# A change to a kernel

A Trainium2 kernel in raw Bass. Each change is traced through the code before it is run; then its result is given, and at the end why.

## The inputs

From the reference program:

~~~python
kernel_name = 'mk_gnn_ffn_d2_gnn_r8_d41df2'
~~~

The reference program's inputs, by name, type and shape:

~~~text
x: float32 [6250, 256]
src: int32 [100000]
dst: int32 [100000]
edge_weight: float32 [100000]
L0_gnn_W0: float32 [256, 256]
L0_gnn_as0: float32 [4, 64]
L0_gnn_ad0: float32 [4, 64]
L0_gnn_b0: float32 [256]
L0_gnn_W1: float32 [256, 256]
L0_gnn_as1: float32 [4, 64]
L0_gnn_ad1: float32 [4, 64]
L0_gnn_b1: float32 [256]
L0_gnn_W2: float32 [256, 256]
L0_gnn_as2: float32 [4, 64]
L0_gnn_ad2: float32 [4, 64]
L0_gnn_b2: float32 [256]
L0_ffn_Wr: float32 [256, 8]
L0_ffn_W1s: float32 [256, 1024]
L0_ffn_b1s: float32 [1024]
L0_ffn_W2s: float32 [1024, 256]
L0_ffn_b2s: float32 [256]
L0_ffn_W1p: float32 [8, 256, 1024]
L0_ffn_b1p: float32 [8, 1024]
L0_ffn_W2p: float32 [8, 1024, 256]
L0_ffn_b2p: float32 [8, 256]
L1_gnn_W1: float32 [256, 256]
L1_gnn_b1: float32 [256]
L1_gnn_W2: float32 [256, 256]
L1_gnn_b2: float32 [256]
L1_ffn_sW1: float32 [256, 256]
L1_ffn_sb1: float32 [256]
L1_ffn_sW2: float32 [256, 128]
L1_ffn_sb2: float32 [128]
L1_ffn_sW3: float32 [128, 256]
L1_ffn_sb3: float32 [256]
L1_ffn_eW1: float32 [4, 256, 128]
L1_ffn_eb1: float32 [4, 128]
L1_ffn_eW2: float32 [4, 128, 64]
L1_ffn_eb2: float32 [4, 64]
L1_ffn_eW3: float32 [4, 64, 256]
L1_ffn_eb3: float32 [4, 256]
L1_ffn_gW: float32 [256, 4]
L1_ffn_gb: float32 [4]
~~~

## The kernel

This version passes the check below. Parts that the changes do not touch are left out, as marked.

~~~python
from contextlib import ExitStack
import numpy as np
import concourse.bass as bass
from concourse import mybir
F32 = mybir.dt.float32
I32 = mybir.dt.int32
U32 = mybir.dt.uint32
BF16 = mybir.dt.bfloat16
ALU = mybir.AluOpType
ACT = mybir.ActivationFunctionType
AX = mybir.AxisListType
P = 128
D = 256
NN = 6250
NE = 100000
NT = -(-NN // P)
NP = NT * P
EC = -(-NE // P)
EP = EC * P
H = 4
# ... lines 21 to 29 left out
GP = 7
GB = W * GP
NG = -(-EC // GB)
# ... lines 33 to 38 left out
SLOTS = 2 * GB
# ... lines 40 to 44 left out
AW = D + 2 * H
HB = H * GB
TB = NG * GB
UT = 7
NB = NT // UT
CH = UT * P // 2
assert UT * NB == NT and CH <= 512
E0, F0 = 8, 1024
E1 = 4
# ... lines 54 to 61 left out
    def stage(self):
        return Stage(self)
# ... lines 64 to 66 left out
        self.kit, self.sems = kit, []
    def sb(self, name, shape, dt=F32):
        self.kit.n += 1
        return self.enter_context(self.kit.nc.sbuf_tensor(f"{name}_{self.kit.n}", shape, dt))
    def ps(self, name, shape, dt=F32):
        self.kit.n += 1
        n = int(np.prod(shape[1:]))
        whole = self.enter_context(self.kit.nc.psum_tensor(f"{name}_{self.kit.n}", [P, -(-n // 512) * 512], dt))
        view = whole[0:shape[0], 0:n]
        if len(shape) == 2:
            return view
        names = "abcd"[:len(shape) - 1]
        return view.rearrange(f"p ({' '.join(names)}) -> p {' '.join(names)}", **dict(zip(names, shape[1:])))
    def sem(self, name):
        self.kit.n += 1
        if not self.sems:
            self.callback(self.zero_sems)
        s = self.kit.nc.alloc_semaphore(f"{name}_{self.kit.n}")
        self.sems.append(s)
        return s
    def pool_sem(self, name):
        self.kit.n += 1
        return self.kit.nc.alloc_semaphore(f"{name}_{self.kit.n}")
# ... lines 90 to 93 left out
            def _(pool):
                for s in self.sems:
                    pool.sem_clear(s)
# ... lines 97 to 100 left out
        self.eng, self.sem, self.n = eng, sem, 0
# ... lines 102 to 115 left out
            def _(pool):
                nc.gpsimd.memset(c.ident[:, :], 0.0).then_inc(zeroed, 1)
                nc.gpsimd.memset(c.ones[:, :], 1.0).then_inc(made, 1)
                pool.wait_ge(zeroed, 1)
                nc.gpsimd.affine_select(out=c.ident[:, :], in_=c.ident[:, :], compare_op=ALU.not_equal,
                                        fill=1.0, base=0, pattern=[[-1, P]], channel_multiplier=1
                                        ).then_inc(made, 1)
                nc.gpsimd.iota(iota_i[:, :], pattern=[[1, P + 1]], base=0, channel_multiplier=0
                               ).then_inc(counted, 1)
            @block.vector
            def _(dve):
                dve.wait_ge(counted, 1)
                nc.vector.tensor_copy(c.iota[:, :], iota_i[:, :]).then_inc(made, 1)
def step_tables(nc, kit, c, a):
    with kit.stage() as st:
        sb, ps, sem = st.sb, st.ps, st.sem
# ... lines 132 to 136 left out
        junk = sb("junk", [P, EC])
# ... lines 138 to 174 left out
        table = sem("table")
# ... lines 176 to 179 left out
        fetched = st.pool_sem("fetched")
# ... lines 181 to 183 left out
        turned = sem("turned")
        kept = sem("kept")
# ... lines 186 to 216 left out
            def _(pool):
                nc.gpsimd.iota(gnum_i[:, :], pattern=[[P, GC]], base=0, channel_multiplier=1).then_inc(numbered, 1)
                nc.gpsimd.iota(c.far_i[:, :], pattern=[[0, P]], base=FAR, channel_multiplier=0).then_inc(numbered, 1)
                nc.gpsimd.memset(zsp[:, :], 0.0).then_inc(numbered, 1)
                pool.wait_ge(asked, 1)
                pool.wait_ge(table, 2 * 16)
                pool.indirect_dma_start(found_i[:, :], None, c.t_dst,
                                        bass.IndirectOffsetOnAxis(ap=sought_i[:, 0:1], axis=0)).then_inc(answered, 16)
                pool.wait_ge(chosen, 1)
                for k in range(GC):
                    at = bass.IndirectOffsetOnAxis(ap=te_i[:, k:k + 1], axis=0)
                    pool.indirect_dma_start(rows_d[:, k, :], None, c.t_dst, at).then_inc(fetched, 16)
# ... lines 229 to 336 left out
            def _(act):
                act.wait_ge(ends_put, 1)
                for j in range(2):
                    nc.scalar.activation(c.last[:, j * (EC // 2):(j + 1) * (EC // 2)], plast[:, j, 0:EC // 2], ACT.Copy
                                         ).then_inc(ends_kept, 1)
# ... lines 342 to 368 left out
def norm_stage(nc, kit, c, a, X, add, outs, want, route=None):
    project, turn = want == "project", want != "rows"
    with kit.stage() as st:
        sb, ps, sem = st.sb, st.ps, st.sem
# ... lines 373 to 380 left out
        pT = [ps(f"pT{k}", [P, 2, P]) for k in range(2)] if turn else None
# ... lines 382 to 385 left out
        normed = sem("normed")
        turned = sem("turned")
        kept = sem("kept")
        rowed = sem("rowed")
        stored = sem("stored")
        passed = [sem(f"passed{k}") for k in range(4)]
        if project:
            xt = sb("xt", [P, UT, 2, P])
            hs = sb("hs", [P, UT, D + 2 * H])
            pH = [ps(f"pH{k}", [P, D + 2 * H]) for k in range(2)]
            prod = sem("prod")
            hkept = sem("hkept")
# ... lines 398 to 422 left out
                def _(pool):
                    with pool.Fori(0, NB) as i:
                        pool.wait_ge(read, i + 1)
                        pool.sem_inc(passed[3], 1)
                        pool.dma_start(xin[:, ds((i & 1) * UT, UT), :], a["x"][ds(i * (UT * P), UT * P), :].rearrange(
                            "(k p) d -> p k d", p=P)).then_inc(loaded, 16)
                        pool.wait_ge(loaded, (i + 1) * 16)
                        pool.sem_inc(passed[3], 1)
            if want in ("rows", "both"):
                @block.sync
                def _(sp):
                    with sp.Fori(0, NB) as i:
                        if want == "rows":
                            sp.wait_ge(normed, (i + 1) * UT)
                        else:
                            sp.wait_ge(rowed, i + 2)
                        sp.dma_start(outs["rows"][ds(i * (UT * P), UT * P), :].rearrange("(k p) d -> p k d", p=P),
                                     outs["rows_sb"][:, ds(i * UT, UT), :]).then_inc(stored, 16)
                    sp.wait_ge(stored, 16 * NB)
            elif project:
                @block.sync
                def _(sp):
                    for k in range(UT):
                        sp.sem_inc(hstored[k], 16)
                    with sp.Fori(0, NB) as i:
                        for k in range(UT):
                            sp.wait_ge(hkept, i * UT + (k + 1 + UT))
                            r = ds((i * UT + k) * P, P)
                            sp.dma_start(outs["rows"][r, :], hs[:, k, 0:RW]).then_inc(hstored[k], 16)
                    for k in range(UT):
                        sp.wait_ge(hstored[k], 16 * NB + 16)
# ... lines 454 to 510 left out
                def root(i):
                    act.wait_ge(varied, i + 2)
                    nc.scalar.activation(std[:, :, :], mv[:, :, 1:2], ACT.Sqrt, bias=eps[:, :]).then_inc(rooted, 1)
# ... lines 514 to 568 left out
                                    nc.tensor.matmul(logits[:, m, :], outs["sbuf"][:, h, m * P:(m + 1) * P], wr[:, h, :],
                                                     start=(h == 0), stop=(h == 1))
# ... lines 571 to 590 left out
def block_tables(nc, kit, c, a):
    L = len(c.wps)
    with kit.stage() as st:
        sb, ps, sem = st.sb, st.ps, st.sem
# ... lines 595 to 598 left out
        turned = sb("turned", [NG, 2, HB])
        pt = ps("pt", [NG, 2, HB])
        filled, stored, cuts, loaded = sem("filled"), sem("stored"), sem("cuts"), sem("loaded")
        reduced, put, kept, bounced = sem("reduced"), sem("put"), sem("kept"), sem("bounced")
# ... lines 603 to 607 left out
        clear, w_turned, w_kept, prod, done = sem("clear"), sem("w_turned"), sem("w_kept"), sem("prod"), sem("done")
# ... lines 609 to 619 left out
        with nc.Block() as block:
            @block.sync
            def _(sp):
# ... lines 623 to 628 left out
                for k in range(2):
                    at = c.pens[k:k + 1, :].rearrange("o (m e) -> o m e", m=NG)
# ... lines 631 to 656 left out
            def _(pool):
                for i in range(NB):
                    pool.wait_ge(asked, i + 1)
                    for t in range(i * UT, (i + 1) * UT):
                        pool.indirect_dma_start(found_i[:, t, :], None, c.t_dst,
                                                bass.IndirectOffsetOnAxis(ap=block_i[:, t:t + 1], axis=0)
                                                ).then_inc(answered[i], 16)
# ... lines 664 to 738 left out
def attention_pass(nc, kit, c, table, accs):
    OWN = -(-EC * H // AW)
    with kit.stage() as st:
        sb, ps, sem = st.sb, st.ps, st.sem
        rows = sb("rows", [P, SLOTS, AW])
# ... lines 744 to 767 left out
        turned, ended, rowed, rkept, carried = sem("turned"), sem("ended"), sem("rowed"), sem("rkept"), sem("carried")
# ... lines 769 to 781 left out
        weighed, cleared, summed, kept = sem("weighed"), sem("cleared"), sem("summed"), sem("kept")
        differed, scaled = sem("differed"), sem("scaled")
        passed = [sem(f"passed{k}") for k in range(4)]
        LINKS = 13
        def tiles_of(eng, m):
            low = eng.value_load(c.units[0:1, 0, ds(m)], min_val=0, max_val=NT - 1)
# ... lines 788 to 791 left out
        with nc.Block() as block:
# ... lines 793 to 828 left out
            def _(dve):
# ... lines 830 to 865 left out
                done = ch.n
# ... lines 867 to 871 left out
                def differ(tile):
                    v.tensor_copy(both[:, 0, :], old[:, D:AW])
                    linked(v.tensor_copy(both[:, 1:2, :], accs[:, ds(tile), D:AW]))
                    linked(v.tensor_scalar(gone[:, :, :], both[:, :, 0:H], 0.5, -BIG, ALU.is_lt, ALU.mult))
                    linked(v.tensor_tensor(gone[:, :, :], gone[:, :, :], both[:, :, H:2 * H], ALU.add))
                    linked(v.tensor_tensor(peak[:, :], gone[:, 0, :], gone[:, 1, :], ALU.max))
                    v.tensor_tensor(gone[:, :, :], gone[:, :, :], peak[:, :].rearrange("p (o h) -> p o h", o=1)
                                    .to_broadcast([P, 2, H]), ALU.subtract).then_inc(differed, 1)
                def scale_sums(tile):
                    t = accs[:, ds(tile), :]
                    v.tensor_tensor(by_head(t[:, :, 0:D]), by_head(t[:, :, 0:D]), wide(scale[:, 1:2, :]), ALU.mult)
                    v.tensor_tensor(t[:, :, D:RW], t[:, :, D:RW], scale[:, 1:2, :], ALU.mult)
# ... lines 884 to 892 left out
                def weigh(h, l):
                    r = rows[:, h * GB + l * W:h * GB + l * W + W, 0:D].rearrange("p s (h f) -> p s h f", h=H)
                    w = pw[:, 0, :, l * W:l * W + W].rearrange("p h (s o) -> p s h o", o=1)
                    v.tensor_tensor(r, r, w.to_broadcast([P, W, H, HD]), ALU.mult).then_inc(weighed, 1)
                def hots(q):
                    for j in range(2):
                        dve.wait_ge(stepped, q * 2 + (j + 1))
                        v.tensor_tensor(hot[j][:, :, :],
                                        lanes[:, :, :].to_broadcast([P, 2, P]),
                                        c.drel[:, ds(q * W + j * 2, 2)].rearrange("p (k o) -> p k o", o=1)
                                        .to_broadcast([P, 2, P]), ALU.is_equal).then_inc(hot_made, 1)
# ... lines 904 to 908 left out
                with dve.Fori(0, NG // 2) as i:
                    for h in range(2):
                        m = i * 2 + h
                        base = m * LINKS + done
                        count[0] = 0
                        before = dve.snap(low_at, min_val=0, max_val=NT - 1)
                        low = dve.snap(high_at, min_val=0, max_val=NT - 1)
                        pen = flat(c.penT[:, 0, ds(m), :])
                        for k, n in enumerate((HALF, GB - HALF)):
                            dve.wait_ge(landed[h][k], (i + 1) * (16 * n))
# ... lines 919 to 926 stand in the diff
                        linked(v.scalar_tensor_tensor(out=x[:, :], in0=x[:, :], scalar=SLOPE, in1=x[:, :],
                                                      op0=ALU.mult, op1=ALU.max))
# ... lines 929 to 941 stand in the diff
                        linked(v.tensor_tensor_scan(up[:, :], pen, x[:, :], carry[:, 0:1], ALU.add, ALU.max))
                        linked(v.tensor_tensor_scan(top[:, ::-1], shut[:, ::-1], up[:, ::-1], carry[:, 1:2],
                                                    ALU.add, ALU.max))
                        v.tensor_tensor(less[:, :], x[:, :], top[:, :], ALU.subtract).then_inc(lowered, 1)
                        v.scalar_tensor_tensor(out=first[:, :], in0=pen, scalar=0.0, in1=top[:, :],
# ... lines 947 to 952 stand in the diff
                        weigh(h, 0)
                        v.tensor_copy(ix[:, h, :], c.idx[:, ds((m + 2) * GB, GB)]).then_inc(index_put, 1)
                        high = dve.value_load(c.units[0:1, 0, ds(m + 1)], min_val=0, max_val=NT - 1)
# ... lines 956 to 962 stand in the diff
                        dve.reg_mov(low_at, low)
                        dve.reg_mov(high_at, high)
                        assert count[0] == LINKS
                base = NG * LINKS + done
                count[0] = 0
                last = dve.value_load(c.units[0:1, 0, NG - 1:NG], min_val=0, max_val=NT - 1)
                dve.wait_ge(kept, NU + 2)
                differ(last)
                dve.wait_ge(scaled, NG + 1)
                scale_sums(last)
# ... lines 973 to 975 left out
            def _(act):
                with act.Fori(0, NG) as m:
                    low, high = tiles_of(act, m)
                    act.wait_ge(differed, m + 1)
                    nc.scalar.activation(scale[:, :, :], gone[:, :, :], ACT.Exp).then_inc(scaled, 1)
# ... lines 981 to 983 left out
                    with act.Fori(low, high) as n:
                        u = m + n
                        act.wait_ge(summed, u + 1)
                        nc.scalar.activation(accs[:, ds(n), :].rearrange("p o d -> p (o d)"),
                                             acc[:, ds(u & 1), 0:AW].rearrange("p o d -> p (o d)"), ACT.Copy
                                             ).then_inc(kept, 1)
                act.wait_ge(differed, NG + 1)
                nc.scalar.activation(scale[:, :, :], gone[:, :, :], ACT.Exp).then_inc(scaled, 1)
            @block.tensor
            def _(pe):
# ... lines 994 to 998 left out
                nc.tensor.transpose(pflag, flag[:, :], c.ident[:, :]).then_inc(rows_in, 1)
# ... lines 1000 to 1048 left out
def edge_pass(nc, kit, c, table, accs):
    with kit.stage() as st:
        sb, ps, sem = st.sb, st.ps, st.sem
        rows = sb("rows", [P, SLOTS, D])
# ... lines 1053 to 1064 left out
        copied = sem("copied")
# ... lines 1066 to 1068 left out
        kept = sem("kept")
        passed = [sem(f"passed{k}") for k in range(4)]
        def tiles_of(eng, m):
            low = eng.value_load(c.units[0:1, 0, ds(m)], min_val=0, max_val=NT - 1)
            high = eng.value_load(c.units[0:1, 0, ds(m + 1)], min_val=0, max_val=NT - 1)
            return low, high + 1
        with nc.Block() as block:
# ... lines 1076 to 1097 left out
            def _(dve):
# ... lines 1099 to 1111 left out
                def hots(q):
                    for j in range(2):
                        dve.wait_ge(stepped, q * 2 + (j + 1))
                        v.tensor_tensor(hot[j][:, :, :],
                                        lanes[:, :, :].to_broadcast([P, 2, P]),
                                        c.drel[:, ds(q * W + j * 2, 2)].rearrange("p (k o) -> p k o", o=1)
                                        .to_broadcast([P, 2, P]), ALU.is_equal).then_inc(hot_made, 1)
# ... lines 1119 to 1122 left out
                with dve.Fori(0, NG // 2) as i:
                    for h in range(2):
                        m = i * 2 + h
                        before = dve.snap(low_at, min_val=0, max_val=NT - 1)
                        low = dve.snap(high_at, min_val=0, max_val=NT - 1)
# ... lines 1128 to 1151 left out
            def _(act):
                with act.Fori(0, NG) as m:
                    low, high = tiles_of(act, m)
                    act.wait_ge(saved, m + 1)
                    with act.Fori(low, high) as n:
                        u = m + n
                        act.wait_ge(summed, u + 1)
                        nc.scalar.activation(accs[:, ds(n), 0:D].rearrange("p o d -> p (o d)"),
                                             acc[:, ds(u & 1), 0:D].rearrange("p o d -> p (o d)"), ACT.Copy
                                             ).then_inc(kept, 1)
# ... lines 1162 to 1193 left out
def attention_end(nc, kit, c, table, accs, outs):
    project = "sbuf" not in outs
    with kit.stage() as st:
        sb, ps, sem = st.sb, st.ps, st.sem
# ... lines 1198 to 1201 left out
        fin = sb("fin", [P, UT, D])
        xt = sb("xt", [P, UT, 2, P])
        hs = sb("hs", [P, UT, D + 2 * H])
        pT = [ps(f"pT{k}", [P, 2, P]) for k in range(2)]
        pH = [ps(f"pH{k}", [P, D + 2 * H]) for k in range(2)]
        loaded = [sem(f"loaded{i}") for i in range(NB)]
        stored = [sem(f"stored{k}") for k in range(UT)]
        own, fin_made, turned = sem("own"), sem("fin_made"), sem("turned")
        differed, exped = sem("differed"), sem("exped")
        kept, prod, hkept = sem("kept"), sem("prod"), sem("hkept")
# ... lines 1212 to 1215 left out
        with nc.Block() as block:
            if project:
                @block.gpsimd
                def _(pool):
                    for t in range(NT):
                        pool.wait_ge(hkept, t + 1 + UT)
                        first_terms(pool, c, t).then_inc(spread, 16)
                    pool.wait_ge(spread, 16 * NT)
            @block.vector
            def _(dve):
# ... lines 1226 to 1246 left out
                for i in range(NB):
# ... lines 1248 to 1260 left out
                    for k in range(UT):
                        t = slice(i * UT + k, i * UT + k + 1)
                        bias = c.gbias[:, :].rearrange("p (o d) -> p o d", o=1)
# ... lines 1264 to 1267 left out
                            v.tensor_tensor(outs["sbuf"][:, t, :], accs[:, t, 0:D], bias, ALU.add).then_inc(fin_made, 1)
            if not project:
                @block.sync
                def _(sp):
                    for i in range(NB):
                        sp.dma_start(own_row[:, i * UT:(i + 1) * UT, :], table[i * (UT * P):(i + 1) * (UT * P), 0:D]
                                     .rearrange("(k p) d -> p k d", p=P)).then_inc(loaded[i], 16)
                    for i in range(NB):
                        sp.wait_ge(loaded[i], 16)
                @block.scalar
                def _(act):
                    act.wait_ge(differed, 1)
                    nc.scalar.activation(part[:, :, :, :], gone[:, :, :, :], ACT.Exp).then_inc(exped, 1)
            if project:
# ... lines 1282 to 1305 left out
                def _(act):
                    act.wait_ge(differed, 1)
                    nc.scalar.activation(part[:, :, :, :], gone[:, :, :, :], ACT.Exp).then_inc(exped, 1)
                    act.sem_inc(kept, UT)
                    act.sem_inc(hkept, UT)
                    with act.Fori(0, NB) as i:
                        for k in range(UT + 1):
                            if k < UT:
                                act.wait_ge(turned, i * UT + (k + 1 + UT))
                                act.wait_ge(prod, i * UT + (k + 1))
                                act.sem_inc(passed[2], 1)
                                nc.scalar.activation(xt[:, k, :, :], pT[k % 2][:, :, :], ACT.Copy).then_inc(kept, 1)
                            if k:
                                m = k - 1
                                act.wait_ge(prod, i * UT + (m + 1 + UT))
                                act.wait_ge(stored[m], i * 16 + 16)
                                act.sem_inc(passed[2], 1)
                                nc.scalar.activation(hs[:, m, :], pH[m % 2][:, :], ACT.Copy)
                                nc.scalar.activation(c.logit[:, ds(i * UT + m), :].rearrange("p o d -> p (o d)"),
                                                     pH[m % 2][:, D:D + 2 * H], ACT.Copy).then_inc(hkept, 1)
                @block.sync
                def _(sp):
                    for i in range(NB):
                        sp.dma_start(own_row[:, i * UT:(i + 1) * UT, :], table[i * (UT * P):(i + 1) * (UT * P), 0:D]
                                     .rearrange("(k p) d -> p k d", p=P)).then_inc(loaded[i], 16)
                    for k in range(UT):
                        sp.sem_inc(stored[k], 16)
                    with sp.Fori(0, NB) as i:
                        for k in range(UT):
                            sp.wait_ge(hkept, i * UT + (k + 1 + UT))
                            r = ds((i * UT + k) * P, P)
                            sp.dma_start(outs["rows"][r, :], hs[:, k, 0:RW]).then_inc(stored[k], 16)
                    for k in range(UT):
                        sp.wait_ge(stored[k], 16 * NB + 16)
def mix_end(nc, kit, c, acc, table, outs):
# ... lines 1341 to 1354 stand in the diff
                for i in range(NB):
# ... lines 1356 to 1361 stand in the diff
                v = nc.vector
                dve.sem_inc(hkept, UT)
                dve.sem_inc(made, UT)
                for t in range(NT + 2):
                    if t < NT:
                        k = t % UT
                        if not k:
                            dve.wait_ge(emb_in, (t // UT + 1) * 16)
                        dve.wait_ge(turned, t + 1)
                        v.scalar_tensor_tensor(out=fin[:, k, :], in0=outs["sbuf"][:, t, :], scalar=1.0,
                                               in1=acc(slice(t, t + 1)).rearrange("p o d -> p (o d)"),
                                               op0=ALU.add, op1=ALU.mult).then_inc(fin_made, 1)
                    if t > 1:
                        m = t - 2
# ... lines 1376 to 1382 stand in the diff
            @block.tensor
            def _(pe):
                pe.sem_inc(turned, UT)
                for t in range(NT + 1):
                    k = t % UT
                    if t < NT:
# ... lines 1389 to 1407 stand in the diff
                act.sem_inc(kept, UT)
                act.sem_inc(squared, 1)
                for t in range(NT + 2):
                    if t < NT:
                        act.wait_ge(turned, UT + t + 1)
                        if t >= UT:
                            act.wait_ge(prod, t - UT + 1)
                        nc.scalar.activation(xt[:, t % UT, :, :], pT[t % 2][:, :, :], ACT.Copy).then_inc(kept, 1)
                    if t > 1:
# ... lines 1417 to 1419 left out
                        nc.scalar.activation(squares[:, :], outs["sbuf"][:, m, :], ACT.Square,
                                             accum_out=outs["sumsq"][:, m:m + 1]).then_inc(squared, 1)
def router(nc, kit, c, pG, E, gbias, at_f, w1, w2, gate):
    with kit.stage() as st:
        sb, ps, sem = st.sb, st.ps, st.sem
        logits = sb("logits", [P, NT, 8])
        best = sb("best", [P, NT, 8])
        at = sb("at", [P, NT, 8], U32)
# ... lines 1428 to 1480 left out
            def _(act):
                act.wait_ge(asked, 1)
                nc.scalar.activation(ex[:, :, :], ex[:, :, :], ACT.Exp).then_inc(given, 1)
                act.wait_ge(asked, 2)
                nc.scalar.activation(dd[:, :, :], dd[:, :, :], ACT.Exp).then_inc(given, 1)
                if gbias is not None:
                    act.wait_ge(asked, 3)
                    nc.scalar.activation(w2[:, :, :], w2[:, :, :], ACT.Exp).then_inc(given, 1)
def assign_slots(nc, kit, c, pick, slot_i, group_i):
    with kit.stage() as st:
        sb, ps, sem = st.sb, st.ps, st.sem
        row_i, row = sb("row_i", [P, 1], I32), sb("row", [P, 1])
        before = sb("before", [P, P])
# ... lines 1494 to 1506 left out
        with nc.Block() as block:
            @block.gpsimd
            def _(pool):
                nc.gpsimd.iota(row_i[:, :], pattern=[[0, 1]], base=0, channel_multiplier=1).then_inc(numbered, 1)
            @block.tensor
            def _(pe):
                pe.wait_ge(ready, 1)
                nc.tensor.matmul(pre[:, :], before[:, :], tot[:, :], start=True, stop=True)
                nc.tensor.matmul(cnt[:, :], c.ones[:, :], tot[:, :], start=True, stop=True).then_inc(summed, 1)
            @block.vector
            def _(dve):
# ... lines 1518 to 1534 left out
                v.tensor_scalar(before[:, :], c.iota[:, 0:P], row[:, :], None, ALU.is_gt).then_inc(ready, 1)
# ... lines 1536 to 1545 left out
                ch.link(v.tensor_tensor(rank[:, :, :], rank[:, :, :], base[:, :, :].to_broadcast([P, NT, E0]), ALU.add))
                for j in range(2):
                    ch.link(v.tensor_tensor(hit[j][:, :, :], hit[j][:, :, :], rank[:, :, :], ALU.mult))
                    ch.link(v.tensor_reduce(slot[:, :, j], hit[j][:, :, :], AX.X, ALU.add))
                ch.link(v.tensor_copy(slot_i[:, :, :], slot[:, :, :]))
def experts_gelu(nc, kit, c, a, rows, slot_i, gates, group_i, slots_in, X, hT, room):
    with kit.stage() as st:
        sb, ps, sem = st.sb, st.ps, st.sem
        w1 = [sb(f"w1{b}", [P, 2, F0]) for b in range(2)]
        w2 = [sb(f"w2{b}", [P, FT0, D]) for b in range(2)]
        b1 = [sb(f"b1{b}", [P, FT0]) for b in range(2)]
# ... lines 1557 to 1563 stand in the diff
        zero = room[:, 1024:1024 + D]
        spare_i = sb("spare_i", [P, SLOTS], I32)
        node_i = sb("node_i", [P, NT], I32)
# ... lines 1567 to 1569 left out
        w_loaded = [st.pool_sem(f"w_loaded{b}") for b in range(2)]
        put = st.pool_sem("put")
# ... lines 1572 to 1580 left out
        kind_put, stored = st.pool_sem("kind_put"), st.pool_sem("stored")
        done = sem("done")
# ... lines 1583 to 1591 left out
        def load_weights(pool, e, b):
            for to, fr in ((w1[b][:, :, :], a["W1all"][e, :, :].rearrange("o (k p) f -> p (o k) f", p=P)),
# ... lines 1594 to 1596 left out
                pool.dma_start(to, fr).then_inc(w_loaded[b], 16)
        with nc.Block() as block:
# ... lines 1599 to 1642 left out
            def _(sp):
                def load(g):
# ... lines 1645 to 1647 left out
                    for a in range(P // 32):
                        to = xg[a * 32:a * 32 + 32, :, :].rearrange("i k (u j) -> i (k u) j", j=32)
                        for k in range(2):
                            at = k * P + a * 32
# ... lines 1652 to 1718 left out
            def _(dve):
# ... lines 1720 to 1744 left out
                def shared():
                    dve.wait_ge(w_loaded[0], 64)
                    with dve.Fori(0, SHG - 1) as g:
# ... lines 1748 to 1751 left out
                        v.tensor_tensor(x, x, ys[:, :, :], ALU.add).then_inc(made, 1)
# ... lines 1753 to 1757 left out
                    v.tensor_tensor(x, x, ys[:, 0:n, :], ALU.add).then_inc(made, 1)
                    dve.wait_ge(made, SHG + 1)
                    dve.sem_inc(done, 1)
                def expert(span, b, loads):
                    if isinstance(loads, int):
                        return shared()
                    dve.wait_ge(w_loaded[b], loads * 64)
                    dve.sem_inc(passed[3], 1)
                    with dve.Fori(*span) as g:
                        copy(g + 1)
                        dve.wait_ge(stored, g * 32)
# ... lines 1769 to 1773 left out
                        v.tensor_tensor(ys[:, :, :], ys[:, :, :], kind[:, ds(g * 2, 2), 1:2].to_broadcast([P, 2, D]),
                                        ALU.mult).then_inc(made, 1)
                    dve.wait_ge(made, span[1] + 1)
# ... lines 1777 to 1812 stand in the diff
                ch = Chain(dve, own)
                v.memset(eps[:, :], LN_EPS).then_inc(varied, 1)
                def vary(i):
                    tiles = X[:, i * UT:(i + 1) * UT, :]
                    dve.wait_ge(loaded[i % R], (i // R + 1) * 16)
                    v.tensor_tensor(tiles, tiles, routed[:, i % R, :, :], ALU.add).then_inc(added, 1)
                    dve.wait_ge(added, i + 1)
                    for k in range(UT):
                        ins = v.bn_stats(stats[:, k, :], X[:, i * UT + k, :])
# ... lines 1822 to 1826 left out
                def norm(i):
                    dve.wait_ge(rooted, i + 1)
                    ch.link(v.reciprocal(rstd[:, :], std[:, i % 2, :]))
                    for k in range(UT):
                        t = i * UT + k
                        v.tensor_scalar(emb[:, t, :], X[:, t, :], mv[:, i % 2, k, 0:1], rstd[:, k:k + 1],
                                        ALU.subtract, ALU.mult).then_inc(normed, 1)
                    dve.wait_ge(normed, (i + 1) * UT)
# ... lines 1835 to 1839 left out
def experts_relu(nc, kit, c, a, xT, gate, X, out):
    with kit.stage() as st:
        sb, ps, sem = st.sb, st.ps, st.sem
# ... lines 1843 to 1853 left out
        loaded, up, bent, down, added, stored = (sem(x) for x in (
            "loaded", "up", "bent", "down", "added", "stored"))
        emptied, turned, flat, gates_out, gated, biased = (sem(x) for x in (
# ... lines 1857 to 1861 left out
        with nc.Block() as block:
# ... lines 1863 to 1952 left out
            def _(act):
# ... lines 1954 to 1959 left out
                with act.Fori(0, NB) as i:
                    act.wait_ge(down, i * UT + 1)
                    for m in range(2):
                        cols = slice(m * CH, (m + 1) * CH)
                        for j in range(9):
# ... lines 1965 to 1967 left out
                            if j < 6:
                                to, fr = h1[:, j, cols], pb[:, 0:CH]
                                bias = sb1[:, j:j + 1] if j < 2 else eb1[:, j - 2:j - 1]
                            elif j == 6:
                                to, fr, bias = h2[:, cols], pb[:, 0:CH], sb2[:, :]
                            else:
                                to, fr, bias = g2[:, j - 7, cols], pb[:, 0:CH], eb2[:, j - 7:j - 6]
                            nc.scalar.activation(to, fr, ACT.Relu, bias=bias).then_inc(bent, 1)
            @block.vector
            def _(dve):
# ... lines 1978 to 1982 left out
                for i in range(NB):
# ... lines 1984 to 2000 left out
                    for t in range(UT):
# ... lines 2002 to 2004 left out
                        v.tensor_tensor(X[:, n, :], X[:, n, :], p3[t % 4][:, 0:D], ALU.add).then_inc(added, 1)
class Consts:
    pass
def loads(nc, kit, pairs):
    with kit.stage() as st:
        loaded = st.sem("loaded")
        with nc.Block() as block:
            @block.sync
            def _(sp):
                for to, fr in pairs:
                    sp.dma_start(to, fr).then_inc(loaded, 16)
                sp.wait_ge(loaded, 16 * len(pairs))
def program(nc, a, out):
    kit = Kit(nc)
    c = Consts()
    def dram(name, shape, dt=F32):
        return nc.dram_tensor(name, shape, dt).ap()
    c.t_dst = dram("t_dst", [TROWS, P], I32)
    c.spread = dram("spread", [EP, H])
    c.pens = dram("pens", [2, TB * P])
    c.d_rows = dram("d_rows", [H, TB * P])
    c.pass_d = dram("pass_d", [NG, 2, HB])
    c.gates = dram("gates", [NT * E1, P])
# ... lines 2028 to 2033 stand in the diff
    with kit.stage() as whole:
        c.ident, c.ones = whole.sb("ident", [P, P]), whole.sb("ones", [P, P])
# ... lines 2036 to 2042 left out
        X = accs[:, :, 0:D]
        with kit.stage() as gat:
# ... lines 2045 to 2051 left out
            c.gbiases = [gat.sb(f"gbias{l}", [P, D]) for l in range(3)]
# ... lines 2053 to 2063 left out
            norm_stage(nc, kit, c, a, None, "input", {"rows": table[0]}, "project")
            for layer in range(3):
                attention_pass(nc, kit, c, table[layer % 2], accs)
                c.wp, c.gbias = c.wps[min(layer + 1, 2)], c.gbiases[layer]
                outs = ({"rows": table[(layer + 1) % 2]} if layer < 2
                        else {"sbuf": X})
                attention_end(nc, kit, c, table[layer % 2], accs, outs)
        with kit.stage() as rest:
            xT = rest.sb("xT", [P, 2, NP])
# ... lines 2073 to 2078 stand in the diff
                    w1, w2 = moe.sb("w1", [P, NT, 1]), moe.sb("w2", [P, NT, 1])
# ... lines 2080 to 2086 stand in the diff
                                   (wr, pG))
                        router(nc, kit, c, pG, E0, None, pick, w1, w2, None)
# ... lines 2089 to 2107 stand in the diff
                mix_end(nc, kit, c, lambda t: sums[:, t, :], emb, {"sbuf": rows, "w": w, "sumsq": sumsq})
                inverse_norms(nc, kit, sumsq)
                with kit.stage() as route:
                    pG = route.ps("pG", [P, NT, E1])
                    norm_stage(nc, kit, c, a, X, "scaled", {"sbuf": xT, "adds": rows, "scale": sumsq}, "turned",
                               (gw, pG))
# ... lines 2114 to 2126 stand in the diff
        with nc.Block() as block:
            @block.scalar
            def _(act):
                nc.scalar.activation(s[:, :], s[:, :], ACT.Sqrt).then_inc(rooted, 1)
            @block.vector
            def _(dve):
                dve.wait_ge(rooted, 1)
                nc.vector.tensor_scalar(s[:, :], s[:, :], 1e-12, None, ALU.max).then_inc(own, 1)
                dve.wait_ge(own, 1)
                nc.vector.reciprocal(s[:, :], s[:, :]).then_inc(own, 1)
def kernel(**inputs):
# ... lines 2138 to 2141 left out
    v["x"] = np.concatenate([v["x"], np.zeros((NP - NN, D), v["x"].dtype)])
# ... lines 2143 to 2165 left out
~~~

## The check

Each version is built for the chip and then run in the instruction-level simulator with its race detector on. The run must end, and the outputs must be finite and agree with the reference within bounds. A version can fail by a data race, a semaphore race, a deadlock, NaN or inf, wrong values, a read of memory that it has not written, or a refusal by the build. The simulator fills memory that was never written with NaN and refuses most reads of bytes that still belong to an earlier tile. The race detector takes semaphore waits and drains, with what follows from them, as order. Queue order serves between TensorE's matmuls and transposes, except in the row-tile case below; on another engine it does not order a compute instruction's write after an earlier compute instruction's read, whatever the distance. It also counts as data races, when nothing orders them, two engines on one PSUM bank and 32-partition quadrant, reads included; two matmuls from different row tiles of one tiling mode into one bank and quadrant; and two Pool instructions in which different Q7 cores both read or both write the same 16 partitions, the cores being counted from each operand's start partition. A wait on an engine's compute instruction covers its earlier compute instructions. Most reads of SBUF or PSUM bytes last written under another tensor's name are refused, padding included.

## Change 1, to the kernel above

~~~diff
--- before.py
+++ after.py
@@ -919,8 +919,6 @@
                         group = slice(h * GB, (h + 1) * GB)
                         v.tensor_copy(terms[:, :, :], rows[:, group, D:RW].rearrange("p b h -> p h b")
                                       ).then_inc(picked, 1)
-                        dve.wait_ge(kept, m + low + 2)
-                        differ(before)
                         linked(v.tensor_copy(shut[:, :], flat(c.penT[:, 1, ds(m), :])))
                         dve.wait_ge(turned, m + 1)
                         linked(v.tensor_tensor(x[:, :], pS[:, :], flat(c.dT[:, ds(m), :]), ALU.add))
@@ -929,13 +927,15 @@
                         linked(v.tensor_tensor_scan(up[:, :], pen, x[:, :], -BIG, ALU.add, ALU.max))
                         v.tensor_tensor_scan(top[:, ::-1], shut[:, ::-1], up[:, ::-1], -BIG, ALU.add, ALU.max
                                              ).then_inc(ended, 1)
-                        dve.wait_ge(scaled, m + 1)
-                        scale_sums(before)
+                        dve.wait_ge(kept, m + low + 2)
+                        differ(before)
                         dve.wait_ge(rowed, m + 1)
                         dve.wait_ge(run_in[h], (i + 1) * 16)
                         v.tensor_tensor_scan(fore[:, 1:HB + 1], run[:, h, 0, :], prow[:, 0, :], -BIG, ALU.add, ALU.max)
                         v.tensor_tensor_scan(back[:, HB - 1::-1], run[:, h, 1, ::-1], prow[:, 1, ::-1], -BIG,
                                              ALU.add, ALU.max).then_inc(rkept, 1)
+                        dve.wait_ge(scaled, m + 1)
+                        scale_sums(before)
                         scale_old()
                         dve.wait_ge(carried, m + 3)
                         linked(v.tensor_copy(carry[:, :], pcar[:, :]))
@@ -947,6 +947,7 @@
                                                op0=ALU.is_lt, op1=ALU.mult).then_inc(firsts, 1)
                         merge(before)
                         v.tensor_copy(old[:, :], flat(accs[:, ds(low), :])).then_inc(saved, 1)
+                        hots(m * GP + low)
                         dve.wait_ge(paid, m + 1)
                         v.tensor_copy(rows[:, group, D:AW].rearrange("p b (k h) -> p b k h", k=2),
                                       pw[:, :, :, :].rearrange("p k h b -> p b k h"))
@@ -956,7 +957,7 @@
                         for l in range(GP - 1):
                             if l:
                                 weigh(h, l)
-                            hots(m * GP + low + l)
+                                hots(m * GP + low + l)
                         weigh(h, GP - 1)
                         with dve.Fori(m * GP + (GP - 1) + low, m * GP + GP + high) as q:
                             hots(q)
@@ -1341,14 +1342,15 @@
     with kit.stage() as st:
         sb, ps, sem = st.sb, st.ps, st.sem
         fin = sb("fin", [P, UT, D])
-        xt = sb("xt", [P, UT, 4, P])
-        pT = [ps(f"pT{k}", [P, 4, P]) for k in range(2)]
+        xt = sb("xt", [P, UT, 2, P])
+        ego = sb("ego", [P, 2, UT, D])
+        pT = [ps(f"pT{k}", [P, 2, P]) for k in range(2)]
         pH = [ps(f"pH{k}", [P, D]) for k in range(2)]
         junk = sb("junk", [P, D])
         squares = sb("squares", [P, D])
         fin_made, turned, kept = sem("fin_made"), sem("turned"), sem("kept")
         prod, hkept, made, squared = sem("prod"), sem("hkept"), sem("made"), sem("squared")
-        emb_in = sem("emb_in")
+        emb_in, ego_in = sem("emb_in"), [sem(f"ego_in{k}") for k in range(2)]
         with nc.Block() as block:
             @block.sync
             def _(sp):
@@ -1356,6 +1358,11 @@
                     sp.dma_start(outs["sbuf"][:, i * UT:(i + 1) * UT, :],
                                  table[i * UT * P:(i + 1) * UT * P, :].rearrange("(k p) d -> p k d", p=P)
                                  ).then_inc(emb_in, 16)
+                    if i > 1:
+                        sp.wait_ge(hkept, i * UT)
+                    sp.dma_start(ego[:, i % 2, :, :],
+                                 c.ego[i * UT * P:(i + 1) * UT * P, :].rearrange("(k p) d -> p k d", p=P)
+                                 ).then_inc(ego_in[i % 2], 16)
                     sp.wait_ge(emb_in, (i + 1) * 16)
             @block.vector
             def _(dve):
@@ -1376,7 +1383,10 @@
                         dve.wait_ge(prod, m + 1)
                         if m:
                             dve.wait_ge(made, UT + m)
-                        v.tensor_tensor(junk[:, :], pH[m % 2][:, :], c.gbias[:, :], ALU.add).then_inc(hkept, 1)
+                        if not m % UT:
+                            dve.wait_ge(ego_in[m // UT % 2], (m // UT // 2 + 1) * 16)
+                        v.tensor_tensor(junk[:, :], pH[m % 2][:, :], ego[:, m // UT % 2, m % UT, :], ALU.add
+                                        ).then_inc(hkept, 1)
                         dve.wait_ge(hkept, UT + m + 1)
                         v.scalar_tensor_tensor(out=outs["sbuf"][:, m, :], in0=junk[:, :], scalar=SLOPE,
                                                in1=junk[:, :], op0=ALU.mult, op1=ALU.max).then_inc(made, 1)
@@ -1389,19 +1399,17 @@
                         pe.wait_ge(fin_made, t + 1)
                         if t > 1:
                             pe.wait_ge(kept, UT + t - 1)
-                        for f in range(4):
-                            from_ = outs["sbuf"][:, t, :] if f < 2 else fin[:, k, :]
-                            at = f % 2 * P
-                            ins = nc.tensor.transpose(pT[t % 2][:, f, :], from_[:, at:at + P], c.ident[:, :])
+                        for f in range(2):
+                            ins = nc.tensor.transpose(pT[t % 2][:, f, :], fin[:, k, f * P:(f + 1) * P], c.ident[:, :])
                         ins.then_inc(turned, 1)
                     if t:
                         m = t - 1
                         pe.wait_ge(kept, UT + m + 1)
                         if m > 1:
                             pe.wait_ge(hkept, UT + m - 1)
-                        for f in range(4):
+                        for f in range(2):
                             ins = nc.tensor.matmul(pH[m % 2][:, :], xt[:, m % UT, f, :], outs["w"][:, f, :],
-                                                   start=(f == 0), stop=(f == 3))
+                                                   start=(f == 0), stop=(f == 1))
                         ins.then_inc(prod, 1)
             @block.scalar
             def _(act):
@@ -1557,7 +1565,7 @@
         b2 = [sb(f"b2{b}", [P, D]) for b in range(2)]
         xg = sb("xg", [P, 2, GS])
         xt = sb("xt", [P, 2, GS])
-        ys = sb("ys", [P, 2, D])
+        ys = room[:, 2048:2048 + 2 * D].rearrange("p (k d) -> p k d", d=D)
         SLOTS = (MAXG + 1) * 2
         kind = room[:, 0:SLOTS * 2].rearrange("p (s c) -> p s c", c=2)
         kind_of = room[:, 512:512 + NT * 4].rearrange("p (t j c) -> p t j c", j=2, c=2)
@@ -1777,36 +1785,106 @@
                     dve.sem_inc(done, 1)
                 copy(0)
                 experts(dve, expert)
-def combine(nc, kit, c, X, emb, table):
+def combine(nc, kit, c, a, X, emb, table, room):
     R = 3
     with kit.stage() as st:
-        sb, sem = st.sb, st.sem
-        routed = sb("routed", [P, R, UT, D])
+        sb, ps, sem = st.sb, st.ps, st.sem
+        w = sb("w", [P, 2, D])
+        bias = sb("bias", [P, 2, D])
+        xt = sb("xt", [P, 2, 2, P])
+        ego = sb("ego", [P, 2, UT, D])
+        pT = [ps(f"pT{k}", [P, 2, P]) for k in range(2)]
+        pH = [ps(f"pH{k}", [P, D]) for k in range(2)]
+        fetched, joined, copied = sem("fetched"), sem("joined"), sem("copied")
+        turned, kept, prod, egos = sem("turned"), sem("kept"), sem("prod"), sem("egos")
+        ego_out = st.pool_sem("ego_out")
+        routed = room.rearrange("p (r k d) -> p r k d", r=R, d=D)
         stats = sb("stats", [P, UT, 6])
         mv = sb("mv", [P, 2, UT, 2])
         std, rstd, eps = sb("std", [P, 2, UT]), sb("rstd", [P, UT]), sb("eps", [P, 1])
         loaded = [sem(f"loaded{k}") for k in range(R)]
         own, added, varied, rooted = sem("own"), sem("added"), sem("varied"), sem("rooted")
         normed, stored = sem("normed"), sem("stored")
+        def store(eng, i):
+            eng.wait_ge(normed, (i + 1) * UT)
+            eng.dma_start(table[i * UT * P:(i + 1) * UT * P, :].rearrange("(k p) d -> p k d", p=P),
+                          emb[:, i * UT:(i + 1) * UT, :]).then_inc(stored, 16)
         with nc.Block() as block:
             @block.sync
             def _(sp):
+                sp.dma_start(w[:, :, :], a["W1T"].rearrange("(k p) n -> p k n", p=P)).then_inc(fetched, 16)
+                for k, name in enumerate(("L1_gnn_b1", "L1_gnn_b2")):
+                    sp.dma_start(bias[:, k, :], a[name].rearrange("(o n) -> o n", o=1).to_broadcast([P, D])
+                                 ).then_inc(fetched, 16)
                 for i in range(NB):
                     if i >= R:
                         sp.wait_ge(added, i - R + 1)
                     sp.dma_start(routed[:, i % R, :, :],
                                  c.routed[i * UT * P:(i + 1) * UT * P, :].rearrange("(k p) d -> p k d", p=P)
                                  ).then_inc(loaded[i % R], 16)
+                    if i:
+                        store(sp, i - 1)
+                store(sp, NB - 1)
+                sp.wait_ge(stored, 16 * NB)
+            @block.tensor
+            def _(pe):
+                pe.wait_ge(fetched, 48)
+                for t in range(NT + 1):
+                    if t < NT:
+                        pe.wait_ge(normed, t + 1)
+                        if t > 1:
+                            pe.wait_ge(kept, t - 1)
+                        for f in range(2):
+                            ins = nc.tensor.transpose(pT[t % 2][:, f, :], emb[:, t, f * P:(f + 1) * P], c.ident[:, :])
+                        ins.then_inc(turned, 1)
+                    if t:
+                        m = t - 1
+                        pe.wait_ge(kept, m + 1)
+                        if m > 1:
+                            pe.wait_ge(copied, m - 1)
+                        for f in range(2):
+                            ins = nc.tensor.matmul(pH[m % 2][:, :], xt[:, m % 2, f, :], w[:, f, :],
+                                                   start=(f == 0), stop=(f == 1))
+                        ins.then_inc(prod, 1)
+            @block.gpsimd
+            def _(pool):
+                pool.wait_ge(fetched, 48)
+                nc.gpsimd.tensor_tensor(bias[:, 0, :], bias[:, 0, :], bias[:, 1, :], ALU.add).then_inc(joined, 1)
+                pool.wait_ge(joined, 1)
+                for t in range(NT):
+                    i, k = t // UT, t % UT
+                    pool.wait_ge(copied, t + 1)
+                    row = ego[:, i % 2, k, :]
+                    nc.gpsimd.tensor_tensor(row, row, bias[:, 0, :], ALU.add).then_inc(egos, 1)
+                    if k == UT - 1:
+                        pool.wait_ge(egos, t + 1)
+                        pool.dma_start(c.ego[i * UT * P:(i + 1) * UT * P, :].rearrange("(k p) d -> p k d", p=P),
+                                       ego[:, i % 2, :, :]).then_inc(ego_out, 16)
+                pool.wait_ge(ego_out, NB * 16)
             @block.scalar
             def _(act):
-                for i in range(NB):
+                def root(i):
                     act.wait_ge(varied, i + 2)
                     nc.scalar.activation(std[:, i % 2, :], mv[:, i % 2, :, 1], ACT.Sqrt, bias=eps[:, :]
                                          ).then_inc(rooted, 1)
-                    act.wait_ge(normed, (i + 1) * UT)
-                    act.dma_start(table[i * UT * P:(i + 1) * UT * P, :].rearrange("(k p) d -> p k d", p=P),
-                                  emb[:, i * UT:(i + 1) * UT, :]).then_inc(stored, 16)
-                act.wait_ge(stored, 16 * NB)
+                def take(m):
+                    i = m // UT
+                    if not m % UT and i > 1:
+                        act.wait_ge(ego_out, (i - 1) * 16)
+                    act.wait_ge(prod, m + 1)
+                    nc.scalar.activation(ego[:, i % 2, m % UT, :], pH[m % 2][:, :], ACT.Copy).then_inc(copied, 1)
+                root(0)
+                for i in range(NB):
+                    if i < NB - 1:
+                        root(i + 1)
+                    for t in range(i * UT, (i + 1) * UT):
+                        act.wait_ge(turned, t + 1)
+                        if t > 1:
+                            act.wait_ge(prod, t - 1)
+                        nc.scalar.activation(xt[:, t % 2, :, :], pT[t % 2][:, :, :], ACT.Copy).then_inc(kept, 1)
+                        if t:
+                            take(t - 1)
+                take(NT - 1)
             @block.vector
             def _(dve):
                 v = nc.vector
@@ -2028,6 +2106,7 @@
     slots_in = dram("slots_in", [(MAXG + 1) * GS, D])
     c.slots_in = slots_in
     c.slot_of = dram("slot_of", [(MAXG + 1) * GS, 2])
+    c.ego = dram("ego", [NP, D])
     c.routed = dram("routed", [NP + P, D])
     table = [dram(f"table{k}", [NP, RW]) for k in range(2)]
     emb = dram("emb", [NP, D])
@@ -2073,6 +2152,7 @@
             gate = rest.sb("gate", [P, NT, E1])
             gw, gb = rest.sb("gw", [P, 2, E1]), rest.sb("gb", [P, 1, E1])
             with kit.stage() as st:
+                w = st.sb("w", [P, 2, D])
                 with kit.stage() as moe:
                     rows = moe.sb("rows", [P, NT, D])
                     pick = moe.sb("pick", [P, NT, 2])
@@ -2080,7 +2160,11 @@
                     slot_i = moe.sb("slot_i", [P, NT, 2], I32)
                     group_i = moe.sb("group_i", [1, E0 + 2], I32)
                     wr = moe.sb("wr", [P, 2, E0])
-                    loads(nc, kit, [(wr[:, :, :], a["L0_ffn_Wr"].rearrange("(k p) e -> p k e", p=P))])
+                    loads(nc, kit, [
+                        (wr[:, :, :], a["L0_ffn_Wr"].rearrange("(k p) e -> p k e", p=P)),
+                        (w[:, :, :], a["W2T"].rearrange("(k p) n -> p k n", p=P)),
+                        (gw[:, :, :], a["L1_ffn_gW"].rearrange("(k p) e -> p k e", p=P)),
+                        (gb[:, 0, :], a["L1_ffn_gb"].rearrange("e o -> o e").to_broadcast([P, E1]))])
                     with kit.stage() as route:
                         pG = route.ps("pG", [P, NT, E0])
                         norm_stage(nc, kit, c, a, X, "input", {"sbuf": xT, "rows": slots_in, "rows_sb": rows}, "both",
@@ -2089,19 +2173,8 @@
                     assign_slots(nc, kit, c, pick, slot_i, group_i)
                     hT = xT[:, 0, 0:FT0 * GS].rearrange("p (f s) -> p f s", f=FT0)
                     experts_gelu(nc, kit, c, a, rows, slot_i, (w1, w2), group_i, slots_in, X, hT, xT[:, 1, :])
-                    combine(nc, kit, c, X, rows, emb)
+                    combine(nc, kit, c, a, X, rows, emb, xT[:, 0, 0:3 * UT * D])
                 sumsq = st.sb("sumsq", [P, NT])
-                w = st.sb("w", [P, 4, D])
-                c.gbias = st.sb("gbias", [P, D])
-                b = st.sb("b", [P, D])
-                loads(nc, kit, [
-                    (w[:, 0:2, :], a["W1T"].rearrange("(k p) n -> p k n", p=P)),
-                    (w[:, 2:4, :], a["W2T"].rearrange("(k p) n -> p k n", p=P)),
-                    (c.gbias[:, :], a["L1_gnn_b1"].rearrange("(o n) -> o n", o=1).to_broadcast([P, D])),
-                    (b[:, :], a["L1_gnn_b2"].rearrange("(o n) -> o n", o=1).to_broadcast([P, D])),
-                    (gw[:, :, :], a["L1_ffn_gW"].rearrange("(k p) e -> p k e", p=P)),
-                    (gb[:, 0, :], a["L1_ffn_gb"].rearrange("e o -> o e").to_broadcast([P, E1]))])
-                add_into(nc, kit, c.gbias[:, :], b[:, :])
                 sums = xT[:, :, :].rearrange("p k n -> p (k n)").rearrange("p (t d) -> p t d", d=D)
                 edge_pass(nc, kit, c, emb, sums)
                 rows = st.sb("rows", [P, NT, D])
@@ -2114,13 +2187,6 @@
                     router(nc, kit, c, pG, E1, gb, route.sb("pick", [P, NT, 2]), route.sb("w1", [P, NT, 1]),
                            route.sb("w2", [P, NT, 1]), gate)
             experts_relu(nc, kit, c, a, xT, gate, X, out)
-def add_into(nc, kit, to, ap):
-    with kit.stage() as st:
-        done = st.sem("done")
-        with nc.Block() as block:
-            @block.vector
-            def _(dve):
-                nc.vector.tensor_tensor(to, to, ap, ALU.add).then_inc(done, 1)
 def inverse_norms(nc, kit, s):
     with kit.stage() as st:
         rooted, own = st.sem("rooted"), st.sem("own")
~~~

### Trace

1. Hunks in order.
 - `attention_pass` DVE: the `kept` wait and `differ(before)` move below the `ended` scan. `scaled` and `scale_sums` move below the `rkept` scans. The first `hots` of a group moves above the `paid` wait.
 - `mix_end`: `xt` and `pT` shrink to 2 chunks. A new `ego` [P,2,UT,D] is loaded with `ego_in[2]`, and `ego` replaces `c.gbias`. The matmul loop runs over 2.
 - `experts_gelu`: `ys` becomes `room[:, 2048:2560]`.
 - `combine`: new PE, Pool and ACT work makes `c.ego` = emb·W1 + b1 + b2. `routed` becomes a view of `xT[:, 0, 0:5376]`. The table store moves to SP.
 - `program`: new DRAM tensor `ego`, `w` is [P,2,D] and loaded earlier, `gw` and `gb` are loaded earlier, and `add_into` is gone.

2. Does moving `differ` open a cycle? `dve.wait_ge(kept, m + low + 2)` needs the units of group m-1. Their `hot_made` and `weighed` increments were issued in DVE iteration m-1. ACT waits `differed` m+1 first in its iteration m, after all `kept` of m-1. The DVE increments `differed` without needing anything of ACT's iteration m. `rowed` follows from `ended`, which now comes earlier. No printed line closes a cycle.

3. Hazards of that move. `differ` reads `old` and `accs[before]`; ACT's write of that tile is covered by the `kept` wait, which still precedes it. `gone` was last read by ACT for `scaled` m, which the DVE waited for in trip m-1. `scale` is rewritten only after `differed` m+1, which covers the DVE's earlier reads. `scale_sums` writes `accs`; before `merge` reads them there are `linked` waits, and a wait on a DVE instruction covers the earlier ones. The number of `linked` calls is unchanged, so `assert count[0] == LINKS` holds.

4. The moved `hots(m*GP + low)`: previous group's last q is (m-1)*GP + GP + high' - 1 with high' = low, that is m*GP + low - 1, so the order of q stays consecutive. It waits `stepped` 2q+1, met by group m-1's matmuls, which the earlier `kept` wait already covers. The loop skips l=0 and does l=1..5, then the Fori: the number of `hot_made` increments is the same. It closes at `if l:`.

5. `mix_end`, `ego` slots. For i=2 SP waits `hkept` 14. `hkept` starts at UT=7, so 14 means tiles 0..6 are added, and slot 0 is free. For i=6, 42 means tiles up to 34, block 4, same slot. Could SP hang? Tile (i-1)*UT-1 is added at t=(i-1)*UT+1, needing `emb_in` i*16 and `ego` block i-2, both issued in earlier trips. `ego_in[i % 2]`: block i+2 is issued only after block i was consumed, so `(m // UT // 2 + 1) * 16` is met by one DMA at a time. Closed.

6. `mix_end` values. `outs["w"][:, f, :]` is now W2T, and PE transposes only `fin`. `stop=(f == 1)` ends the pair. The W1 product and both biases come through `ego`. The write of `outs["sbuf"][m]` comes after `prod` m+1, which implies `fin_made` m+1. The `pT` tiles, 256 columns each, are rounded up to a bank by `ps`.

7. Space. `mix_end` stage: fin 7168 + xt 7168 + ego 14336 + junk and squares 2048 = 30720 B. `experts_gelu` has w1 16384 + w2 16384 alone = 32768 B, beside an equal `rows`, X and xT. Moving `ys` out frees 2048 B there and `w` takes 2048 B, so the larger stage is unchanged. `combine` swaps 21504 B of `routed` for w, bias, xt 6144 and ego 14336.

8. `ys` in `room`: 2048..2559 is clear of the printed `kind`, of `kind_of` (512..707) and of `zero` (1024..1279). Lines 1567 to 1569 are left out, so other users of `room` are not visible. `routed` uses xT row 0, where `hT` lay; the experts' block is over by then.

9. `combine`, PE and ACT. t=2: PE waits `kept` 1 before reusing pT[0]. The matmul of m=2 waits `copied` 1 before pH[0]. ACT at t=2 waits `prod` 1 before xt[0]. All counts match, and the banks are separate. `root(i+1)` before the tiles of i: `std` slot (i+1)%2 was read by norm(i-1). The DVE's driving lines 1835 to 1839 are left out, but two slots of `mv` allow a lead of at most one block. SP issues load i before it waits for block i-1, so that lead is fed.

10. `combine`, Pool. The adds work on SBUF, all from partition 0, and `joined` separates the bias sum from its use. `egos` t+1 comes before each DMA. The DMAs go out at t=6, 13, 20, ..., each with `.then_inc(ego_out, 16)`, and the only Pool wait on `ego_out` is the last, `NB * 16`.

11. Who waits on `ego_out` meanwhile? `take(m)`: `if not m % UT and i > 1: act.wait_ge(ego_out, (i - 1) * 16)`. For m=14 it waits for 16, meaning block 0's DMA out of slot 0 is over. Can block 1's DMA be in flight by then? It needs `copied` 14, given by take(13), and `take(7)` has i=1 and does not wait. So Pool may issue DMA 1 while DMA 0 still runs, and ACT reaches take(14) after take(13) and one copy; nothing orders DMA 1's increments behind that wait.

12. Suspicion: do the two DMAs finish in order because both come from Pool? The Trainium skill's DMA page says that two DMAs through the same engine are not ordered, and that two in flight on one semaphore can fill each other's count; it asks for one semaphore per in-flight slot. So 16 can be made up of increments from DMA 0 and DMA 1 together, and ACT would overwrite `ego[:, 0, 0, :]` while DMA 0 still reads it. The same holds at i=3 (32, from DMAs 1 and 2). By contrast `ego_in` has one semaphore per slot, and `landed[h][k]` and `answered[i]` for other Pool DMAs are also split. This suspicion does not close.

13. Rest. The program's loads total four pairs and wait for all. `w` is read in `mix_end` under its own name. `c.ego` is fully written, and `pool.wait_ge(ego_out, NB * 16)` ends that stage's writes.

14. Weighing: space, operands, values and the attention reorder hold on the printed lines. The one fault is the shared `ego_out`: a wait in `take` that increments of two unordered DMAs can meet. It depends on no timing, since no wait separates DMA 0 from DMA 1. The overwrite of slot 0 follows from it, so the semaphore race is the first form. The remaining doubt is whether the detector treats Pool DMAs as ordered. Forecast: a semaphore race on `ego_out` in `combine`.

Verdict before the run: it fails with a semaphore race (chance of passing: 23 in 100).

### Result

The version failed with a semaphore race.

~~~text
SemaphoreRace: Pool (I-13074) increments semaphore 140:ego_out_642 from 16 to 32 and is not ordered after Activation (I-13241)'s wait for it >= 16, which can be met by Pool (I-13058) (incremented it to 16) and also by this update: on hardware the wait may pass after either.
~~~

## Trying a fix

Steps 11 and 12 found it: I-13058 is block 0's DMA, I-13074 block 1's, and I-13241 the wait in take(14) on 140:ego_out_642 for 16. A repair gives each `ego` slot its own semaphore; a wait between the DMAs would tie blocks together unnecessarily.

~~~diff
--- before.py
+++ after.py
@@ -1798,5 +1798,5 @@
         fetched, joined, copied = sem("fetched"), sem("joined"), sem("copied")
         turned, kept, prod, egos = sem("turned"), sem("kept"), sem("prod"), sem("egos")
-        ego_out = st.pool_sem("ego_out")
+        ego_out = [st.pool_sem(f"ego_out{k}") for k in range(2)]
         routed = room.rearrange("p (r k d) -> p r k d", r=R, d=D)
         stats = sb("stats", [P, UT, 6])
@@ -1860,6 +1860,7 @@
                         pool.wait_ge(egos, t + 1)
                         pool.dma_start(c.ego[i * UT * P:(i + 1) * UT * P, :].rearrange("(k p) d -> p k d", p=P),
-                                       ego[:, i % 2, :, :]).then_inc(ego_out, 16)
-                pool.wait_ge(ego_out, NB * 16)
+                                       ego[:, i % 2, :, :]).then_inc(ego_out[i % 2], 16)
+                for k in range(2):
+                    pool.wait_ge(ego_out[k], (NB + 1 - k) // 2 * 16)
             @block.scalar
             def _(act):
@@ -1871,5 +1872,5 @@
                     i = m // UT
                     if not m % UT and i > 1:
-                        act.wait_ge(ego_out, (i - 1) * 16)
+                        act.wait_ge(ego_out[i % 2], i // 2 * 16)
                     act.wait_ge(prod, m + 1)
                     nc.scalar.activation(ego[:, i % 2, m % UT, :], pH[m % 2][:, :], ACT.Copy).then_inc(copied, 1)
~~~

Before block i, `take` waits for i // 2 DMAs on its slot's semaphore. The next DMA there needs `copied` counts given after that wait, so its increments are ordered. With NB = 7 the final counts are 64 and 48. One more semaphore is allocated, which the number 140 leaves likely room for. The remaining risk is a second fault in `edge_pass` or `mix_end`, whose run the first may have hidden; their printed `ego_in` and `hkept` counts hold. Chance of passing: 86 in 100.

The patched version passed the check.

The run confirms that one semaphore per `ego` slot ends the race, and the final waits for 64 and 48 were met; the patched version was not run on a chip. The patch cures the fault: each wait counts only stores out of its own slot. It gives up no overlap, since Pool still issues block 1's store without waiting for block 0's. The printed lines show no other place to mend. I-13058 and I-13074 are the stores of blocks 0 and 1: only this loop's stores increment `ego_out`, it issues them in block order, and the message gives them the counts 16 and 32.

## Why change 1 failed

The rule behind the message: an increment that the wait did not count, and by which the wait can also be met in place of one that it counted, races when it is ordered neither after the wait nor after the increments that the wait counted. Block 1's increments are ordered after neither. The DMA page of the Trainium skill gives the reason: two DMAs in flight on one semaphore can fill each other's count. Before the change `combine` had no `ego` stores, and its table stores on `stored` had only the final wait for all of them, `16 * NB`.

By that page a chip could be harmed too: ACT could overwrite slot 0 while store 0 still reads it (not run).

The trace in hindsight. The forecast of a semaphore race on `ego_out` was right. Step 11 decided it and step 12 supplied the rule; both hold. The result settles step 14's doubt for this case: the checker does not take the increments of these two Pool DMAs on `ego_out`, with no wait between them, as ordered. Step 2's absence of a cycle, step 4's claim that the `kept` wait covers `stepped`, step 8's free columns of `room` and step 9's lead of one block rested partly on left-out lines. The patched version keeps that code and passes, which supports them in the simulator only. No second fault showed.

To carry over. When a double-buffered DMA store is added, check whether the next slot's store can increment the same semaphore while the slot's reuse wait is pending, with nothing ordering it after that wait or after the increments that the wait counts. If so, give each slot its own semaphore and count per slot, or issue the later store only after a wait for the earlier one.
